# A change to a kernel

A Trainium2 kernel in raw Bass. Each change is traced through the code before it is run; then its result is given, and at the end why.

## The inputs

From the reference program:

~~~python
kernel_name = 'mk_audio_tower_d1_tok_audfeat512_r4_2a58a2'
~~~

The reference program's inputs, by name, type and shape:

~~~text
x: float32 [128, 750, 32]
L0_tok_W: float32 [512, 128]
L0_tok_b: float32 [128]
L0_attn_Wq: float32 [8, 128, 64]
L0_attn_Wk: float32 [8, 128, 64]
L0_attn_Wv: float32 [8, 128, 128]
L0_attn_Wlt: float32 [1024, 128]
L0_ffn_Wr: float32 [128, 8]
L0_ffn_br: float32 [8]
L0_ffn_W1: float32 [8, 128, 512]
L0_ffn_b1: float32 [8, 512]
L0_ffn_W2: float32 [8, 512, 128]
L0_ffn_b2: float32 [8, 128]
~~~

## The kernel

This version passes the check below. Parts that the changes do not touch are left out, as marked.

~~~python
from contextlib import ExitStack
import concourse.bass as bass
from concourse import mybir
ALU = mybir.AluOpType
ACT = mybir.ActivationFunctionType
F32 = mybir.dt.float32
F32R = mybir.dt.float32r
I32 = mybir.dt.int32
AX_X = mybir.AxisListType.X
P = 128
B, L, FEAT = 128, 750, 32
PATCH, STRIDE = 16, 8
S = (L - PATCH) // STRIDE + 1
D = 128
# ... lines 15 to 31 left out
RT = CT // P
# ... lines 33 to 38 left out
ROWW = D + 2
TT = 512
TR = TT // P
# ... lines 42 to 46 left out
CEIL = -(-SPARE * TR * ROWW // D)
# ... lines 48 to 60 left out
XRING = 6
# ... lines 62 to 66 left out
UNROLLED = 4 * XRING
# ... lines 68 to 74 left out
def at_least(eng, sem, value):
    if isinstance(value, int) and value <= 0:
        return
    eng.wait_ge(sem, value)
# ... lines 79 to 83 left out
def rows_of_tile(n):
    return HT // P if isinstance(n, int) and n in HALF_TILES else TR
def results_sent(n):
    if isinstance(n, int):
        return 16 * sum(rows_of_tile(m) for m in range(n % 2, n + 1, 2))
    return None
SHORT = 16 * HALVES * (TR - HT // P)
# ... lines 91 to 94 left out
def build(nc, x, tok_w, tok_b, wq, wk, wv, wlt, wr, br, w1, b1, w2, b2, out):
# ... lines 96 to 103 left out
    with ExitStack() as ctx, nc.allow_non_contiguous_dma("biases once"):
        def sb(name, shape, dt=F32, stack=ctx):
            return stack.enter_context(nc.sbuf_tensor(name, shape, dt))
        def sem(name):
            return ctx.enter_context(nc.semaphore(name))
# ... lines 109 to 113 left out
        before, wrc = turnw[:, 0:P], turnw[:, D:LW]
# ... lines 115 to 133 left out
        listing.close()
        wlt_h = sb("wlt_h", [P, AC, D], F32R)
        wlt_l = sb("wlt_l", [P, AC, D], F32R)
        wlt_f = sb("wlt_f", [P, AC - HL, D])
        last = ExitStack()
        ywide = sb("ywide", [P, WIDE, RT, D], stack=last)
        last.close()
        w1s = sb("w1s", [D, NE, W1B], F32R)
        loading = ExitStack()
        w2room = sb("w2room", [P, NE, WB], stack=loading)
        loading.close()
        w2s = sb("w2s", [P, NE, WB], F32R)
        w2raw, w2split = (t[:].rearrange("p e (c h d) -> p e c h d", c=FC, h=2) for t in (w2room, w2s))
        b2T = sb("b2T", [D, NE])
        wrs = sb("wrs", [D, NE])
        brs = sb("brs", [P, NE])
        before_r = sb("before_r", [P, P], F32R)
        ones_r = sb("ones_r", [P, P], F32R)
        power = sb("power", [P, GB])
        rank = sb("rank", [P, RT, NE])
        hidden = ExitStack()
        hid_h = sb("hid_h", [P, FC, TT], F32R, stack=hidden)
        hid_l = sb("hid_l", [P, FC, TT], F32R, stack=hidden)
        hidden.close()
        arow0 = sb("arow0", [P, RT, H * D])
        raw = arow0[:].rearrange("p r n -> p (r n)")
        hch0 = sb("hch0", [D, CT])
        first = ExitStack()
        tokw = sb("tokw", [P, 2 * KC, D], stack=first)
        tokb = sb("tokb", [D, 1], stack=first)
        pair_h = sb("pair_h", [D, H, D], F32R, stack=first)
        pair_l = sb("pair_l", [D, H, D], F32R, stack=first)
        wv_h = sb("wv_h", [D, H, D], F32R, stack=first)
        wv_l = sb("wv_l", [D, H, D], F32R, stack=first)
        w1last_b = sb("w1last_b", [P, NE // 2 * FF], stack=first)
        xin = sb("xin", [NROW, 2, GB, ROW], stack=first)
        xT = sb("xT", [P, KC, GB, NROW], stack=first)
        hT = sb("hT", [D, GT], stack=first)
# ... lines 172 to 196 left out
        hP = sb("hP", [D, RT, GT // RT], stack=first)
        w1last_a = w2room[:].rearrange("p e n -> p (e n)")[:, 2 * H * GT:2 * H * GT + NE // 2 * FF]
        w1last = (w1last_a, w1last_b[:])
        wv_raw = val[:].rearrange("d a b h i -> d (a b h i)")[:, 0:H * D].rearrange("d (h f) -> d h f", h=H)
        first.close()
        h1tok = sb("h1tok", [P, NT, D])
        padi = sb("padi", [1, NE], I32)
        whosei = sb("whosei", [1, TILES], I32)
        wherei = sb("wherei", [1, TILES], I32)
        fillers = sb("fillers", [1, 2, 2])
        real = sb("real", [1, 2, 2], I32)
        second = ExitStack()
        arow = [arow0, sb("arow1", [P, RT, H * D], stack=second)]
        hch = [hch0, sb("hch1", [D, CT], stack=second)]
        aT_h = sb("aT_h", [P, TURNS, CT], F32R, stack=second)
        aT_l = sb("aT_l", [P, TURNS, CT], F32R, stack=second)
# ... lines 213 to 223 stand in the diff
        eq = sb("eq", [P, RT, NE], stack=second)
        key = sb("key", [P, RT, NE], stack=second)
        one = sb("one", [P, 2, RT, NE], stack=second)
        mask_line = sb("mask_line", [P, 2 * RT, NE], F32R, stack=second)
        mask = mask_line[:, RT - 1:2 * RT - 1]
        upto = sb("upto", [P, RT, NE], F32R, stack=second)
        place = sb("place", [P, RT, NE], stack=second)
        top = sb("top", [P, 12, RT], stack=second)
        base = sb("base", [P, NE], stack=second)
        seat = sb("seat", [P, 2, RT, NE], stack=second)
        posf = sb("posf", [P, 2, RT], stack=second)
        posi = sb("posi", [P, 2, 2, RT], I32, stack=second)
        trow = sb("trow", [P, 2, 2, RT, ROWW], stack=second)
        blank = sb("blank", [P, 2, TR, ROWW], stack=second)
        spare_rows = h1tok[:, NT - CEIL:NT].rearrange("p n d -> p (n d)")[:, 0:SPARE * TR * ROWW].rearrange(
            "p (k r w) -> p k r w", k=SPARE, r=TR)
# ... lines 240 to 255 left out
        tin = sb("tin", [P, XRING, TR, ROWW], stack=third)
# ... lines 257 to 260 left out
        ytok = sb("ytok", [P, 2, TR, D], stack=third)
        third.close()
        fourth = ExitStack()
        sb("tile_room", [P, 2 * W1B + WRING * WB + XRING * TR * ROWW + 6 * TT + 2 * TR * D], stack=fourth)
        yearly = sb("yearly", [P, 8, RT, D], stack=fourth)
# ... lines 266 to 281 left out
        ws_small, ws_tok, ws_qk, ws_v, ws_lt, ws_1 = (sem(n) for n in (
            "ws_small", "ws_tok", "ws_qk", "ws_v", "ws_lt", "ws_1"))
        ws_2 = [sem(f"ws_2_{e}") for e in range(NE)]
        cs = sem("cs")
        qkT_done, qkT_kept, pair_done, pair_kept = (sem(n) for n in ("qkT_done", "qkT_kept", "pair_done", "pair_kept"))
        split_v, split_lt, high_kept, low_kept, split_c = (sem(n) for n in (
            "split_v", "split_lt", "high_kept", "low_kept", "split_c"))
        ws_b1, ws_last, w1_based, ws_b2 = (sem(n) for n in ("ws_b1", "ws_last", "w1_based", "ws_b2"))
        x_in = [sem("x_in0"), sem("x_in1")]
        hp_kept = sem("hp_kept")
        xT_done, xT_kept, h_done, h_kept, h_out = (sem(n) for n in ("xT_done", "xT_kept", "h_done", "h_kept", "h_out"))
        htok_done, sixes_kept, moments_kept, var_kept, xcent_kept, rstd_kept, xtok_kept = (sem(n) for n in (
            "htok_done", "sixes_kept", "moments_kept", "var_kept", "xcent_kept", "rstd_kept", "xtok_kept"))
        xnT_kept, xnh_kept, xnl_kept, xn_done, xtokh_kept, xtokl_kept = (sem(n) for n in (
            "xnT_kept", "xnh_kept", "xnl_kept", "xn_done", "xtokh_kept", "xtokl_kept"))
        z_done, z_kept = sem("z_done"), sem("z_kept")
        score_done, peak_kept, cent_kept, exp_kept, total_kept, inv_kept = (sem(n) for n in (
            "score_done", "peak_kept", "cent_kept", "exp_kept", "total_kept", "inv_kept"))
        prob_kept, probT_done, probTh_kept, probTl_kept = (sem(n) for n in (
            "prob_kept", "probT_done", "probTh_kept", "probTl_kept"))
        mix_done, mixh_kept, mixl_kept, val_done, val_kept = (sem(n) for n in (
            "mix_done", "mixh_kept", "mixl_kept", "val_done", "val_kept"))
        val_out = [sem("val_out0"), sem("val_out1")]
        a_in = [sem(f"a_in{k}") for k in range(PIECES)]
# ... lines 306 to 315 stand in the diff
        passed, padi_kept, table_set, ready_kept = (sem(n) for n in (
            "passed", "padi_kept", "table_set", "ready_kept"))
        table, pads_in, spares_in = (sem(n) for n in ("table", "pads_in", "spares_in"))
        tile_in = [sem(f"tile_in{i}") for i in range(XRING)]
        w1_in = [sem("w1_in0"), sem("w1_in1")]
        w2_in = [sem(f"w2_in{i}") for i in range(WRING)]
        xt_done, xh_kept, xl_kept = (sem(n) for n in ("xt_done", "xh_kept", "xl_kept"))
        hid_done, hidh_kept, hidl_kept, part_done = (sem(n) for n in ("hid_done", "hidh_kept", "hidl_kept", "part_done"))
        yT_kept, yt_done, ytok_kept = (sem(n) for n in ("yT_kept", "yt_done", "ytok_kept"))
        y_out = [sem("y_out0"), sem("y_out1")]
        low_landed = [sem(f"low_landed{i}") for i in range(-(-NCH // LOWS))]
        high_landed = [sem(f"high_landed{i}") for i in range(-(-NCH // HIGHS))]
        dve_low, dve_sum, pe_low, pe_sum, pe_sum_kept, real_kept, out_sent = (sem(n) for n in (
            "dve_low", "dve_sum", "pe_low", "pe_sum", "pe_sum_kept", "real_kept", "out_sent"))
# ... lines 330 to 336 stand in the diff
            mm(dst, wh, vh, start=start, stop=False)
            mm(dst, wh, vl, start=False, stop=False)
            return mm(dst, wl, vh, start=False, stop=stop)
        def steps_first(eng, step):
            for g in range(WARM):
                for k in range(UN):
                    step(g, k, g // 2, g % 2)
            with eng.Fori(WARM // 2, NG // 2 - 1) as i:
                for q in (0, 1):
                    for k in range(UN):
                        step(2 * i + q, k, i, q)
            for g in (NG - 2, NG - 1):
                for k in range(UN):
                    step(g, k, NG // 2 - 1, g % 2)
            for k in range(LAG_V):
                step(NG, k, NG // 2, 0)
# ... lines 353 to 362 left out
        def tiles(eng, step):
            for n in range(UNROLLED):
                step(n, n // XRING, n % XRING)
            with eng.Fori(UNROLLED // XRING, (TILES - 2) // XRING) as i:
                for q in range(XRING):
                    step(XRING * i + q, i, q)
            for n in range((TILES - 2) // XRING * XRING, TILES + 1):
                step(n, n // XRING, n % XRING)
# ... lines 371 to 392 left out
        def _(sp):
# ... lines 394 to 445 left out
            def chunk(c, i, q, more):
# ... lines 447 to 466 left out
            def load_tile(n, i, q):
                w = P * rows_of_tile(n)
                row = sp.value_load(wherei[0:1, n:n + 1] if isinstance(n, int) else wherei[0:1, bass.ds(n, 1)],
                                    min_val=0, max_val=SORTED_ROWS - w)
                if isinstance(n, int):
                    at_least(sp, y_out[q % 2], results_sent(n - XRING))
                else:
                    sp.wait_ge(y_out[q % 2], 16 * TR * (XRING // 2 * (i - 1) + q // 2 + 1) - SHORT * (1 - q % 2))
                sp.dma_start(tin[:, q, 0:w // P], sorted_dram[bass.ds(row, w), :].rearrange("(p r) w -> p r w", p=P)
                             ).then_inc(tile_in[q], 16)
# ... lines 477 to 490 left out
            def tile(n, i, q):
# ... lines 492 to 508 left out
                else:
                    if isinstance(n, int) and n + 3 == STAR + PAIRED:
                        sp.wait_ge(table, 2)
                    if not isinstance(n, int) or n + 3 < TILES:
                        load_tile(n + 3, i + (q + 3) // XRING, (q + 3) % XRING)
# ... lines 514 to 518 left out
            below_last, sent = ([sp.value_load(real[0:1, k, half:half + 1], min_val=most[half] - 8 * TR * (REST - PAIRED),
# ... lines 520 to 545 left out
        def _(pool):
# ... lines 547 to 562 left out
            const(pool.affine_select(out=before[:], in_=before[:], compare_op=ALU.is_gt, fill=0.0, base=0,
# ... lines 564 to 570 left out
            def scale_prob(g, k):
# ... lines 572 to 575 left out
                nc.gpsimd.tensor_tensor(prob[:, k % 2], expo[:, k % 2],
                                        inv[:, k % 2].unsqueeze(2).to_broadcast([S, HH, S]), ALU.mult).then_inc(prob_kept, 1)
# ... lines 578 to 581 left out
            def scale_xtok(g):
# ... lines 583 to 586 left out
                nc.gpsimd.tensor_tensor(xtok[:], xcent[:], rstdA[:].unsqueeze(2).to_broadcast([S, GB, D]),
                                        ALU.mult).then_inc(xtok_kept, 1)
# ... lines 589 to 652 left out
            for half in (0, 1):
                lay(pool.iota(trow[:, half, :, :, D:D + 1].bitcast(I32), pattern=[[-T, 2], [1, RT]],
                              base=T + (half - 2) * CT, channel_multiplier=RT))
            lay(pool.memset(trow[:, :, :, :, D - 1:D], 1.0))
            lay(pool.memset(blank[:], 0.0))
            lay(pool.memset(spare_rows, 0.0))
            lay(pool.iota(blank[:, :, :, D:D + 1].bitcast(I32), pattern=[[TT, 2], [1, TR]], base=2 * T,
                          channel_multiplier=TR))
            lay(pool.iota(spare_rows[:, :, :, D:D + 1].bitcast(I32), pattern=[[TT, SPARE], [1, TR]], base=2 * T + NE * TT,
                          channel_multiplier=TR))
# ... lines 663 to 688 left out
            def scatter(c, q, first, last, *after):
                pool_waits(*(after if first else ((trow_kept, 2 * c + 2), (posi_kept, c + 1))))
                for choice, r in [(k // RT, k % RT) for k in range(first, last)]:
                    pool.indirect_dma_start(
                        out=sorted_dram, out_offset=bass.IndirectOffsetOnAxis(ap=posi[:, q, choice, r:r + 1], axis=0),
                        in_=trow[:, q, choice, r], in_offset=None).then_inc(scattered[q], 16)
            def chunk(c, i, q, more):
# ... lines 696 to 710 left out
            def tile(n, i, q):
                m = n - 1
                if is_tile(m):
                    b = (q - 1) % XRING
                    pool_waits((tile_in[b], 16 * ((m // XRING if isinstance(m, int) else i - int(q == 0)) + 1)),
                               (ytok_kept, m + 1))
                    for r in range(rows_of_tile(m)):
                        if r in NEXT_LOW and is_tile(n + 1):
                            pool_waits((hidl_kept, FC * (n + 1) + NEXT_LOW[r]))
                        pool.indirect_dma_start(
                            out=y_dram, out_offset=bass.IndirectOffsetOnAxis(ap=tin[:, b, r, D:D + 1].bitcast(I32), axis=0),
# ... lines 722 to 724 left out
        def _(act):
            A = nc.scalar.activation
# ... lines 727 to 730 left out
            def keep_xT(g, c, room=front_ps[1]):
                at_least(act, xT_done, KC * g + c + 1)
                at_least(act, h_done, g)
                A(xT[:, c], room[:, 0:GB * NROW].rearrange("p (b r) -> p b r", b=GB), ACT.Copy).then_inc(xT_kept, 1)
            def keep_h(g):
# ... lines 736 to 738 left out
                A(hT[:], front_ps[0][:, 0:GT], ACT.Identity, bias=tokb[:]).then_inc(h_kept, 1)
            def keep_xnh(g, q):
# ... lines 741 to 743 left out
                A(xn_h[:], front_ps[0][:, 0:GT], ACT.Copy).then_inc(xnh_kept, 1)
            def keep_xnT(g, q):
                at_least(act, xn_done, g + 1)
                at_least(act, score_done, UN * (g - 1))
                A(xnT[:, q], front_ps[0][:, 0:GT], ACT.Copy).then_inc(xnT_kept, 1)
            def keep_z(g, h, room=front_ps[1]):
                at_least(act, z_done, H * g + h + 1)
                at_least(act, score_done, UN * (g - 1) + (h // HH + 1) * GB)
                A(z[:, :, h, :], room[:, 0:GT].rearrange("d (b j) -> d b j", b=GB), ACT.Copy).then_inc(z_kept, 1)
# ... lines 753 to 755 left out
            A(total[:, 0], ones[0:S, 0:HH], ACT.Copy)
# ... lines 757 to 769 left out
            def step(g, k, i, q):
                gt, kt = back(g, k, LAG_TK)
                if exists(gt):
# ... lines 773 to 775 left out
                    A(probT_h[:, kt % 2], probT_ps[kt % 2][0:S, 0:GT].rearrange("j (h i) -> j h i", h=HH),
# ... lines 777 to 782 left out
                if exists(gm):
# ... lines 784 to 787 left out
                    A(mix_h[:, half * HH:(half + 1) * HH, b, :],
                      mix_ps[:, 0:GT].rearrange("d (h i) -> d h i", h=HH), ACT.Copy).then_inc(mixh_kept, 1)
                keep_zs(g, k, Z_MID)
                if exists(g):
# ... lines 792 to 794 left out
                    A(expo[:, k % 2], cent[:, k % 2], ACT.Exp, scale=1.0 / E).then_inc(exp_kept, 1)
                gv, h = back(g, k, LAG_V)
                if exists(gv):
# ... lines 798 to 802 left out
                    A(val[:, half, :, h % HH, :], val_ps[:, 0:GT].rearrange("f (b i) -> f b i", b=GB),
# ... lines 804 to 810 left out
                if j >= 1 and j % 2 == 1 and (j - 1) // 2 < NE:
                    e = (j - 1) // 2
                    act.wait_ge(w1_based, e + 1)
                    A(w1s[:, e, 0:FF], raw[:, e * FF:(e + 1) * FF], ACT.Copy).then_inc(high_kept, 1)
            steps_first(act, step)
            first_part_computed(act)
            def keep_aTh(c, j):
                m = AC * c + j
                at_least(act, aT_done, m + 1)
                at_least(act, proj_done, m - TURNS + 1)
                dst = aT_h[:, j % TURNS] if j < HL else aT_f[:, j - HL]
                A(dst, turn_ps[j % TURNS][:], ACT.Copy).then_inc(aTh_kept, 1)
            def keep_logits(c):
                at_least(act, res_done, c + 1)
                at_least(act, mask_kept, c)
                at_least(act, square_kept, 2 * c)
                A(lgraw[:].rearrange("p (a b) e -> p a b e", a=2), hl_ps[:, :, :, D:LW], ACT.Copy).then_inc(lean_kept, 1)
            def keep_squares(c, q, half):
                at_least(act, lean_kept, c + 1)
                at_least(act, rstd2_kept, c)
                for r in range(RT // 2 * half, RT // 2 * (half + 1)):
# ... lines 832 to 844 stand in the diff
                act.wait_ge(goal_kept, SETUP)
                for r in range(RT // 2 * half, RT // 2 * (half + 1)):
                    ins = A(trow[:, q, :, r, 0:D - 1], tok_ps[r][:, 0:D - 1].unsqueeze(1).to_broadcast([P, 2, D - 1]),
                            ACT.Identity, scale=rstdB[:, q, r:r + 1], bias=shift[:, q, r:r + 1])
                ins.then_inc(trow_kept, 1)
            def keep_res(c, q):
                at_least(act, res_done, c + 1)
                if isinstance(c, int) and c == NE:
# ... lines 853 to 861 stand in the diff
                w = P * rows_of_tile(n)
                A(x_h[:, q % 2, 0:w], xt_ps[:, 0:w], ACT.Copy).then_inc(xh_kept, 1)
            def keep_hid(n, f):
                at_least(act, hid_done, FC * n + f + 1)
                at_least(act, part_done, FC * (n - 1) + f + 1)
                w = P * rows_of_tile(n)
                A(hid_h[:, f, 0:w], hid_ps[f][:, 0:w], ACT.Relu).then_inc(hidh_kept, 1)
            for j in range(AC):
                keep_aTh(0, j)
            def chunk(c, i, q, more):
# ... lines 872 to 879 stand in the diff
                        keep_logits(c)
                        keep_res(c, q)
                    if j in (2, 3):
                        keep_squares(c, q, j - 2)
# ... lines 884 to 898 stand in the diff
            steps_second(act, chunk)
            def keep_yT(m, b, e):
                at_least(act, part_done, FC * (m + 1))
                at_least(act, yt_done, m - 1)
                bias = b2T[:, e:e + 1] if isinstance(e, int) else b2T[:, bass.ds(e, 1)]
                w = P * rows_of_tile(m)
                A(yT[:, b % 2, 0:w], y_ps[b % 2][:, 0:w], ACT.Identity, bias=bias).then_inc(yT_kept, 1)
            act.wait_ge(ws_b2, 16)
            def tile(n, i, q):
                first = isinstance(n, int) and n == 0
                if is_tile(n) and not first:
                    keep_hid(n, 0)
                if isinstance(n, int) and n == 1:
                    act.wait_ge(ready_kept, READY)
                if isinstance(n, int) and n == STAR + 1:
                    act.wait_ge(table, 1)
                if isinstance(n, int) and n == STAR + PAIRED + 1:
                    act.wait_ge(table, 2)
# ... lines 917 to 922 stand in the diff
                    keep_yT(n - 1, (q - 1) % XRING, e)
                if is_tile(n) and not first:
                    keep_hid(n, 2)
                if is_tile(n + 1):
                    keep_x(n + 1, q + 1)
                if is_tile(n):
                    keep_hid(n, 3)
            tiles(act, tile)
            def send(c):
                if c in BY_TENSOR:
                    n = BY_TENSOR.index(c)
                    act.wait_ge(pe_sum, n + 1)
                    A(h1tok[:, c * RT:(c + 1) * RT].rearrange("p r d -> p (r d)"), sum_ps[n % TBANKS][:], ACT.Copy
                      ).then_inc(pe_sum_kept, 1)
                    act.wait_ge(pe_sum_kept, n + 1)
                else:
# ... lines 939 to 945 left out
        def _(dve):
# ... lines 947 to 967 left out
            def keep_var(g):
                dve.wait_ge(moments_kept, g + 1)
                at_least(dve, rstd_kept, g)
                V.tensor_scalar(varA[:].unsqueeze(2), moments[:, :, 1:2], EPS, None, ALU.add).then_inc(var_kept, 1)
            def keep_xcent(g):
                dve.wait_ge(moments_kept, g + 1)
                at_least(dve, xtok_kept, g)
                V.tensor_tensor(xcent[:], front_ps[0][0:S, :].rearrange("t (b d) -> t b d", b=GB),
                                moments[:, :, 0:1].to_broadcast([S, GB, D]), ALU.subtract).then_inc(xcent_kept, 1)
# ... lines 977 to 1007 left out
            def step(g, k, i, q):
                gs, ks = back(g, k, LAG_S)
                if exists(gs):
                    n = UN * gs + ks
                    at_least(dve, exp_kept, n + 1)
                    V.tensor_reduce(total[:, ks % 2], expo[:, ks % 2], AX_X, ALU.add).then_inc(total_kept, 1)
# ... lines 1014 to 1022 left out
                if exists(gs):
# ... lines 1024 to 1026 left out
                    V.reciprocal(inv[:, ks % 2], total[:, ks % 2]).then_inc(inv_kept, 1)
                if exists(g):
# ... lines 1029 to 1031 left out
                    V.tensor_tensor(cent[:, k % 2], sc, peak[:, k % 2].unsqueeze(2).to_broadcast([S, HH, S]),
# ... lines 1033 to 1058 left out
            steps_first(dve, step)
            first_part_computed(dve)
            def keep_aTl(c, j):
                at_least(dve, aTh_kept, AC * c + j + 1)
                at_least(dve, proj_done, AC * c + j - TURNS + 1)
                V.tensor_tensor(aT_l[:, j % TURNS], turn_ps[j % TURNS][:], aT_h[:, j % TURNS].bitcast(F32),
                                ALU.subtract).then_inc(aTl_kept, 1)
            def keep_h1(c, i, q):
                at_least(dve, proj_done, AC * (c + 1))
                if isinstance(c, int):
                    dve.wait_ge(h_in[q], 16 * (c // 2 + 1))
                else:
                    dve.wait_ge(h_in[q], 8 * (c - q + 2))
                at_least(dve, res_done, c - 1)
                V.tensor_tensor(h1[:, q], proj_ps[:], hch[q][:], ALU.add).then_inc(h1_kept, 1)
            def keep_var2(c):
# ... lines 1075 to 1080 stand in the diff
                step_no[0] += 1
                ins.then_inc(route, 1)
                dve.wait_ge(route, NR * c + step_no[0])
            def take_logits(c, q):
                step_no[0] = 0
                at_least(dve, trow_kept, 2 * c - 2)
                at_least(dve, rstd2_kept, c + 1)
                at_least(dve, lean_kept, c + 1)
                V.scalar_tensor_tensor(shift[:, q], lean, D ** 0.5, rstdB[:, q], ALU.mult, ALU.mult).then_inc(shift_kept, 1)
                link(c, V.tensor_tensor(lg[:], lgraw[:, :, 0:NE], wide(rstdB[:, q]), ALU.mult))
                link(c, V.tensor_tensor(lg[:], lg[:], brs[:].unsqueeze(1).to_broadcast([P, RT, NE]), ALU.add))
            def largest(c, which):
                m = top[:, which]
                link(c, V.tensor_reduce(m, lg[:], AX_X, ALU.max))
                link(c, V.tensor_tensor(eq[:], lg[:], wide(m), ALU.is_equal))
            def first_of_equals(c, which):
                kk = top[:, 4 + which]
                link(c, V.tensor_tensor(key[:], eq[:], rank[:], ALU.mult))
                link(c, V.tensor_reduce(kk, key[:], AX_X, ALU.max))
            def mark_first(c):
                link(c, V.tensor_tensor(one[:, 1], rank[:], wide(top[:, 4]), ALU.is_equal))
            def mark_in_order(c):
                step_no[0] += 1
                V.tensor_tensor(top[:, 8], top[:, 4], top[:, 5], ALU.max).then_inc(route, 1)
                link(c, V.tensor_tensor(top[:, 9], top[:, 4], top[:, 5], ALU.min))
                link(c, V.tensor_tensor(one[:], rank[:].unsqueeze(1).to_broadcast([P, 2, RT, NE]),
                                        top[:, 8:10].unsqueeze(3).to_broadcast([P, 2, RT, NE]), ALU.is_equal))
            def without_first(c):
                link(c, V.scalar_tensor_tensor(lg[:], one[:, 1], -3.0e38, lg[:], ALU.mult, ALU.add))
            def chosen(c):
                at_least(dve, count_done, c)
                step_no[0] += 1
                V.tensor_tensor(mask, one[:, 0], one[:, 1], ALU.add).then_inc(route, 1)
                V.tensor_tensor(top[:, 2], top[:, 1], top[:, 0], ALU.subtract).then_inc(gap_kept, 1)
                dve.wait_ge(route, NR * c + step_no[0])
                line = mask_line[:].bitcast(F32)
                windows = bass.AP(tensor=line.tensor, offset=line.offset,
                                  ap=[list(line.ap[0]), [NE, RT], [1, NE], [NE, RT]])
# ... lines 1119 to 1139 stand in the diff
                                        base[:].unsqueeze(1).to_broadcast([P, RT, NE]), ALU.add))
                link(c, V.tensor_tensor(base[:], count_ps[:, 64 + RT * NE:64 + (RT + 1) * NE], base[:], ALU.add))
                link(c, V.tensor_tensor(seat[:], one[:], place[:].unsqueeze(1).to_broadcast([P, 2, RT, NE]), ALU.mult))
                link(c, V.tensor_reduce(posf[:], seat[:], AX_X, ALU.add))
                V.tensor_copy(posi[:, q], posf[:]).then_inc(posi_kept, 1)
            dve.wait_ge(wrc_done, 1)
            V.memset(wrc[:, NE:NE + 1], -(D ** -1.5)).then_inc(wrc_kept, 1)
            V.tensor_copy(wrc[:, 0:NE], count_ps[:, 0:NE]).then_inc(wrc_kept, 1)
            V.tensor_copy(turnw[:, 0:D], ident[:]).then_inc(wrc_kept, 1)
            for j in range(HL):
                keep_aTl(0, j)
            first_part_over(dve)
            V.tensor_scalar(mask_line[:], ident[:, 0:2 * RT * NE].rearrange("p (r e) -> p r e", e=NE), 0.0, None,
                            ALU.mult).then_inc(wrc_kept, 1)
            dve.wait_ge(wrc_kept, 4)
# ... lines 1155 to 1161 left out
            def choose_star():
                dve.wait_ge(table_set, TABLE_SET)
                nxt(V.tensor_reduce(best[:, 0:1], held[:], AX_X, ALU.max))
                nxt(V.tensor_tensor(star[:], held[:], best[:, 0:1].to_broadcast([1, NE]), ALU.is_equal))
                nxt(V.tensor_tensor(star[:], star[:], rank[0:1, 0], ALU.mult))
                nxt(V.tensor_reduce(best[:, 1:2], star[:], AX_X, ALU.max))
                nxt(V.tensor_tensor(star[:], rank[0:1, 0], best[:, 1:2].to_broadcast([1, NE]), ALU.is_equal))
                nxt(V.tensor_scalar(star_who[:], best[:, 1:2].to_broadcast([1, STAR]), -1.0, float(NE), ALU.mult, ALU.add))
                V.tensor_copy(whosei[:, 0:STAR], star_who[:]).then_inc(ready_kept, 1)
                V.scalar_tensor_tensor(wherei[:, 0:STAR], star_who[:], float(ROOM), star_row[:], ALU.mult, ALU.add
                                       ).then_inc(ready_kept, 1)
            def low_x(n, q):
                at_least(dve, xh_kept, n + 1)
                w = P * rows_of_tile(n)
                V.tensor_tensor(x_l[:, q % 2, 0:w], xt_ps[:, 0:w], x_h[:, q % 2, 0:w].bitcast(F32), ALU.subtract
                                ).then_inc(xl_kept, 1)
            def low_hid(n, f):
                at_least(dve, hidh_kept, FC * n + f + 1)
                w = P * rows_of_tile(n)
# ... lines 1181 to 1183 left out
            def chunk(c, i, q, more):
                after_first = not isinstance(c, int) or c > 0
                if more:
                    keep_aTl(c + 1, 0)
                keep_h1(c, i, q)
                for j in range(AC):
                    if j == 4:
                        keep_var2(c)
                    if more and 0 < j < HL:
                        keep_aTl(c + 1, j)
                    if j == 0 and after_first:
                        if isinstance(c, int) and c == NCH - 2:
                            rows_so_far()
                        step_no[0] = CHOSEN
                        weigh(c - 1, 1 - q)
                        rows_of(c - 1, 1 - q)
                        assert step_no[0] == NR, step_no
                    if isinstance(c, int) and 1 <= c <= NE and j == 2:
                        dve.wait_ge(high_kept, NE + c)
                        V.tensor_tensor(w2split[:, c - 1, :, 1], w2raw[:, c - 1, :, 1], w2split[:, c - 1, :, 0].bitcast(F32),
                                        ALU.subtract).then_inc(low_kept, 1)
                    if isinstance(c, int) and c == NCH - 2 and j == 2:
                        choose_star()
# ... lines 1207 to 1212 stand in the diff
                        low_hid(0, 1)
                    if j == 6:
                        first_of_equals(c, 0)
                        mark_first(c)
                        without_first(c)
                        largest(c, 1)
                    if j == AC - 1:
                        first_of_equals(c, 1)
                        mark_in_order(c)
                        chosen(c)
                        if isinstance(c, int) and c == NCH - 2:
                            low_x(0, 0)
                        assert step_no[0] == CHOSEN, step_no
            steps_second(dve, chunk)
            low_hid(0, 2)
            done = [0]
            def then(ins):
                done[0] += 1
                ins.then_inc(route, 1)
                dve.wait_ge(route, NR * NCH + done[0])
            def last_rows():
                step_no[0] = CHOSEN
# ... lines 1235 to 1237 left out
            one_of = lambda a, n: a.to_broadcast([1, n])
            def count_units():
                then(V.tensor_tensor(held[:], base[0:1], ebase[0:1], ALU.subtract))
                then(V.scalar_tensor_tensor(held[:], star[:], -float(STAR * TT), held[:], ALU.mult, ALU.add))
                then(V.tensor_tensor(holds[:], held[:].unsqueeze(2).to_broadcast([1, NE, UNITS]),
                                     thresholds[:].unsqueeze(1).to_broadcast([1, NE, UNITS]), ALU.is_gt))
                then(V.tensor_reduce(units[:], holds[:], AX_X, ALU.add))
                then(V.tensor_reduce(pairs[:], holds[:, :, 1:UNITS:2], AX_X, ALU.add))
                then(V.tensor_scalar(len_line[:, SEGS:SEGS + NE], pairs[:], 2.0, None, ALU.mult))
                then(V.scalar_tensor_tensor(len_line[:, SEGS + NE:2 * SEGS], pairs[:], -2.0, units[:], ALU.mult, ALU.add))
                line = len_line[:]
                windows = bass.AP(tensor=line.tensor, offset=line.offset + 1, ap=[list(line.ap[0]), [1, SEGS], [1, SEGS]])
                then(V.tensor_reduce(seg_end[:], windows, AX_X, ALU.add))
                then(V.scalar_tensor_tensor(seg_start[:, 0:NE], star[:], float(STAR * TT), ebase[0:1], ALU.mult, ALU.add))
                then(V.scalar_tensor_tensor(seg_start[:, NE:SEGS], pairs[:], float(TT), seg_start[:, 0:NE], ALU.mult, ALU.add))
                then(V.tensor_tensor(jump[:], seg_start[:, 1:SEGS + 1], seg_start[:, 0:SEGS], ALU.subtract))
                then(V.scalar_tensor_tensor(jump[:], len_line[:, SEGS:2 * SEGS], -float(HT), jump[:], ALU.mult, ALU.add))
            def share_units():
# ... lines 1256 to 1259 left out
                then(V.tensor_reduce(split[:], few[:], AX_X, ALU.add))
                then(V.scalar_tensor_tensor(whole[:], paired, 0.5, split[:], ALU.mult, ALU.subtract))
                then(V.tensor_scalar(broken[:], split[:], 2.0, None, ALU.mult))
                then(V.tensor_tensor(odd_from[:], paired, odd_by_half[:], ALU.add))
                then(V.tensor_scalar(spare_from[:], total, 6.0, None, ALU.add))
            def units_of_halves():
# ... lines 1266 to 1268 left out
                then(V.scalar_tensor_tensor(o, n, 0.0, one_of(odd_from[:], HALVES), ALU.is_lt, ALU.mult))
                then(V.tensor_tensor(mine, n, o, ALU.add))
                then(V.tensor_tensor(n, n, one_of(broken[:], HALVES), ALU.subtract))
                then(V.scalar_tensor_tensor(o, n, 0.0, one_of(spare_from[:], HALVES), ALU.is_ge, ALU.mult))
                then(V.tensor_tensor(mine, mine, o, ALU.add))
            def units_of_fulls():
                then(V.tensor_tensor(behind[:], full_no[:], one_of(whole[:], FULLS), ALU.subtract))
                then(V.scalar_tensor_tensor(over[:], behind[:], 0.0, one_of(odd_by_half[:], FULLS), ALU.is_ge, ALU.mult))
                then(V.scalar_tensor_tensor(twice[:], full_no[:], 2.0, one_of(broken[:], FULLS), ALU.mult, ALU.add))
                then(V.tensor_tensor(unit[:, 0:PAIRED:2], over[:, 0:HALVES], twice[:, 0:HALVES], ALU.add))
                then(V.tensor_tensor(unit[:, PAIRED:REST], over[:, HALVES:FULLS], twice[:, HALVES:FULLS], ALU.add))
            def list_tiles(a, b):
                shape = [1, b - a, SEGS]
                then(V.tensor_tensor(past[:, a:b], unit[:, a:b].unsqueeze(2).to_broadcast(shape),
                                     seg_end[:].unsqueeze(1).to_broadcast(shape), ALU.is_ge))
                then(V.tensor_tensor(jumps[:, a:b], past[:, a:b], seg_step[:].unsqueeze(1).to_broadcast(shape), ALU.mult))
                then(V.tensor_reduce(ahead[:, a:b], jumps[:, a:b], AX_X, ALU.add))
                then(V.tensor_copy(whosei[:, STAR + a:STAR + b], ahead[:, a:b]))
                then(V.tensor_tensor(jumps[:, a:b], past[:, a:b], jump[:].unsqueeze(1).to_broadcast(shape), ALU.mult))
                then(V.tensor_reduce(ahead[:, a:b], jumps[:, a:b], AX_X, ALU.add))
                then(V.scalar_tensor_tensor(ahead[:, a:b], unit[:, a:b], float(HT), ahead[:, a:b], ALU.mult, ALU.add))
                V.tensor_tensor(wherei[:, STAR + a:STAR + b], ahead[:, a:b], one_of(seg_start[:, 0:1], b - a), ALU.add
                                ).then_inc(table, 1)
            def count_fillers():
                for k, ends in ((0, NE - 2), (1, SEGS - 1)):
                    for half in (0, 1):
                        first = PAIRED + (STAR + PAIRED + half) % 2
                        then(V.tensor_reduce(fillers[:, k, half:half + 1], past[:, first:REST:2, ends], AX_X, ALU.add))
                for k in (0, 1):
                    for half in (0, 1):
                        V.tensor_scalar(real[:, k, half:half + 1], fillers[:, k, half:half + 1], -16.0 * TR,
                                        float(results_sent(TILES - 1 - (TILES - 1 - half) % 2)), ALU.mult, ALU.add
# ... lines 1301 to 1313 stand in the diff
                        low_hid(n, f)
                if is_tile(n + 1):
                    low_x(n + 1, q + 1)
                if is_tile(n - 1):
                    weigh_y(n - 1, (q - 1) % XRING)
                if is_tile(n):
                    low_hid(n, 3)
                if isinstance(n, int) and n == 0:
                    last_rows()
                    count_units()
                if isinstance(n, int) and n == 1:
                    share_units()
                    units_of_halves()
                    units_of_fulls()
                if isinstance(n, int) and n == 2:
                    list_tiles(0, PAIRED)
# ... lines 1330 to 1334 left out
            def add_low(n, c):
                dve.wait_ge(low_landed[c // LOWS], landed_with(c, LOWS))
                res = h1tok[:, c * RT:(c + 1) * RT]
                V.tensor_tensor(res, res, low_in[c], ALU.add).then_inc(dve_low, 1)
            def add_high(n, c):
# ... lines 1340 to 1342 left out
                V.tensor_tensor(res, res, high_in[c], ALU.add).then_inc(dve_sum, 1)
# ... lines 1344 to 1349 left out
        def _(pe):
# ... lines 1351 to 1501 left out
            def turn_h(c, q):
                at_least(pe, h1_kept, c + 1)
                at_least(pe, trow_kept, 2 * c)
# ... lines 1505 to 1508 left out
            def count(c):
                at_least(pe, mask_kept, c + 1)
# ... lines 1511 to 1514 left out
                ins.then_inc(count_done, 1)
            def turn_tile(n, i, q):
                at_least(pe, tile_in[q % XRING], 16 * (i + q // XRING + 1))
                at_least(pe, xl_kept, n)
                for r in range(rows_of_tile(n)):
                    ins = nc.tensor.transpose(xt_ps[:, r * P:(r + 1) * P], tin[:, q % XRING, r, 0:D], ident[:])
                ins.then_inc(xt_done, 1)
            def first_layer(n, i, q, f):
                b = q % 2
                if f == 0:
                    at_least(pe, xl_kept, n + 1)
                    at_least(pe, w1_in[b], 16 * (XRING // 2 * i + q // 2 + 1))
                at_least(pe, hidl_kept, FC * (n - 1) + f + 1)
                if isinstance(n, int) and n == 0 and f == 3:
                    pe.wait_ge(trow_kept, 2 * NCH)
                w = P * rows_of_tile(n)
                high, low = (w1t[:, b, half * FF + f * P:half * FF + (f + 1) * P] for half in (0, 1))
                three(hid_ps[f][:, 0:w], high, low, x_h[:, b, 0:w], x_l[:, b, 0:w], True, True).then_inc(hid_done, 1)
            mm(count_ps[:, 0:NE], center[:], wrs[:], start=True, stop=True).then_inc(wrc_done, 1)
# ... lines 1534 to 1540 left out
            def chunk(c, i, q, more):
                for j in range(AC + LAG_P):
                    if more and LAG_P <= j < AC:
                        turn_a(c + 1, j, 1 - q)
                    if not more and j == 0:
# ... lines 1546 to 1548 left out
                    if not more and j == 1:
# ... lines 1550 to 1552 left out
                    if not more and j in (3, 4):
                        first_layer(0, 0, 0, j - 2)
                    if more and j >= LAG_P:
                        project(c + 1, j - LAG_P)
                    if more and j >= AC and (not isinstance(c, int) or c + 2 < NCH):
                        turn_a(c + 2, j - AC, q)
            pe.wait_ge(wrc_kept, 4)
            steps_second(pe, chunk)
            def second_layer(n, i, q, f):
                b = q % 2
                if f == 0:
                    at_least(pe, yT_kept, n - 1)
                    at_least(pe, w2_in[q % WRING], 16 * (XRING // WRING * i + q // WRING + 1))
                at_least(pe, hidl_kept, FC * n + f + 1)
                if isinstance(n, int) and n == 1 and f == 0:
                    pe.wait_ge(posi_kept, NCH)
                w = P * rows_of_tile(n)
                high, low = (w2t[:, q % WRING, (2 * f + half) * D:(2 * f + half + 1) * D] for half in (0, 1))
                three(y_ps[b][:, 0:w], high, low, hid_h[:, f, 0:w], hid_l[:, f, 0:w], f == 0, f == FC - 1).then_inc(part_done, 1)
            def turn_y(m, b):
                at_least(pe, yT_kept, m + 1)
                at_least(pe, ytok_kept, m)
                if isinstance(m, int) and m == 0:
                    pe.wait_ge(res_kept, NCH)
                    pe.wait_ge(trow_kept, 2 * NCH)
                for r in range(rows_of_tile(m)):
                    ins = nc.tensor.transpose(yt_ps[:, r * D:(r + 1) * D], yT[:, b, r * P:(r + 1) * P], ident[:])
                ins.then_inc(yt_done, 1)
            def tile(n, i, q):
                now, past_i, past_q = is_tile(n), i if q else i - 1, (q - 1) % XRING
# ... lines 1583 to 1644 left out
~~~

## The check

Each version is built for the chip and then run in the instruction-level simulator with its race detector on. The run must end, and the outputs must be finite and agree with the reference within bounds. A version can fail by a data race, a semaphore race, a deadlock, NaN or inf, wrong values, a read of memory that it has not written, or a refusal by the build. The simulator fills memory that was never written with NaN and refuses most reads of bytes that still belong to an earlier tile. The race detector takes semaphore waits and drains, with what follows from them, as order. Queue order serves between TensorE's matmuls and transposes, except in the row-tile case below; on another engine it does not order a compute instruction's write after an earlier compute instruction's read, whatever the distance. It also counts as data races, when nothing orders them, two engines on one PSUM bank and 32-partition quadrant, reads included; two matmuls from different row tiles of one tiling mode into one bank and quadrant; and two Pool instructions in which different Q7 cores both read or both write the same 16 partitions, the cores being counted from each operand's start partition. A wait on an engine's compute instruction covers its earlier compute instructions. Most reads of SBUF or PSUM bytes last written under another tensor's name are refused, padding included.

## Change 1, to the kernel above

~~~diff
--- before.py
+++ after.py
@@ -213,11 +213,12 @@
         aT_f = sb("aT_f", [P, AC - HL, CT], stack=second)
         h1 = sb("h1", [D, 2, CT], stack=second)
         square = sb("square", [P, RT, D], stack=second)
-        sb("behind_tiles", [P, 1068], stack=second)
+        sb("behind_tiles", [P, 1060], stack=second)
         lgraw = sb("lgraw", [P, RT, NE + 1], stack=second)
         lean = lgraw[:, :, NE]
         varB = sb("varB", [P, RT], stack=second)
-        lnvar = sb("lnvar", [P, RT], stack=second)
+        devB = sb("devB", [P, RT], stack=second)
+        gate = sb("gate", [P, 2, TR], stack=second)
         rstdB = sb("rstdB", [P, 2, RT], stack=second)
         shift = sb("shift", [P, 2, RT], stack=second)
         lg = sb("lg", [P, RT, NE], stack=second)
@@ -306,10 +307,10 @@
         h_in = [sem("h_in0"), sem("h_in1")]
         aT_done, aTh_kept, aTl_kept, proj_done, h1_kept = (sem(n) for n in (
             "aT_done", "aTh_kept", "aTl_kept", "proj_done", "h1_kept"))
-        wrc_done, wrc_kept, lean_kept, square_kept, var2_kept, lnvar_kept, rstd2_kept, shift_kept = (sem(n) for n in (
-            "wrc_done", "wrc_kept", "lean_kept", "square_kept", "var2_kept", "lnvar_kept", "rstd2_kept", "shift_kept"))
-        route, mask_kept, gap_kept, gapexp_kept, count_done, posi_kept = (sem(n) for n in (
-            "route", "mask_kept", "gap_kept", "gapexp_kept", "count_done", "posi_kept"))
+        wrc_done, wrc_kept, lean_kept, square_kept, var2_kept, dev2_kept, rstd2_kept, shift_kept = (sem(n) for n in (
+            "wrc_done", "wrc_kept", "lean_kept", "square_kept", "var2_kept", "dev2_kept", "rstd2_kept", "shift_kept"))
+        route, mask_kept, gap_kept, gate_kept, count_done, posi_kept = (sem(n) for n in (
+            "route", "mask_kept", "gap_kept", "gate_kept", "count_done", "posi_kept"))
         trow_kept, res_done, res_kept, goal_kept = (sem(n) for n in (
             "trow_kept", "res_done", "res_kept", "goal_kept"))
         scattered = [sem("scattered0"), sem("scattered1")]
@@ -330,7 +331,7 @@
         Z_FIRST = {6: 9, 7: 11}
         Z_MID = {2: 5, 3: 7, 5: 8}
         Z_THEN = {1: 4, 2: 6, 6: 10}
-        NR = 25
+        NR = 22
         block = ctx.enter_context(nc.Block())
         mm = nc.tensor.matmul
         def three(dst, wh, wl, vh, vl, start, stop):
@@ -832,13 +833,6 @@
                     ins = A(square[:, r], tok_ps[r], ACT.Square, scale=D ** -0.5, bias=lean[:, r:r + 1],
                             accum_out=varB[:, r:r + 1])
                 ins.then_inc(square_kept, 1)
-            def keep_lnvar(c):
-                at_least(act, var2_kept, c + 1)
-                A(lnvar[:], varB[:], ACT.Ln).then_inc(lnvar_kept, 1)
-            def keep_rstd2(c, q):
-                at_least(act, lnvar_kept, c + 1)
-                at_least(act, mask_kept, c - 1)
-                A(rstdB[:, q], lnvar[:], ACT.Exp, scale=-0.5).then_inc(rstd2_kept, 1)
             def keep_trow(c, q, half):
                 at_least(act, shift_kept, c + 1)
                 at_least(act, scattered[q], 16 * 2 * RT * (c // 2) if isinstance(c, int) else 8 * 2 * RT * (c - q))
@@ -853,9 +847,16 @@
                     act.wait_ge(spares_in, 16 * SPARE)
                 dst = h1tok[:, c * RT:(c + 1) * RT] if isinstance(c, int) else h1tok[:, bass.ds(c * RT, RT)]
                 A(dst.rearrange("p (a b) d -> p a b d", a=2), hl_ps[:, :, :, 0:D], ACT.Copy).then_inc(res_kept, 1)
-            def keep_gapexp(c):
-                at_least(act, gap_kept, c + 1)
-                A(top[:, 3], top[:, 2], ACT.Exp).then_inc(gapexp_kept, 1)
+            def keep_dev2(c):
+                at_least(act, var2_kept, c + 1)
+                at_least(act, rstd2_kept, c)
+                A(devB[:], varB[:], ACT.Sqrt).then_inc(dev2_kept, 1)
+            def keep_gate(m, i, q):
+                b = (q - 1) % XRING
+                at_least(act, tile_in[b], 16 * ((m // XRING if isinstance(m, int) else i - int(q == 0)) + 1))
+                at_least(act, ytok_kept, m - 1)
+                k = rows_of_tile(m)
+                A(gate[:, b % 2, 0:k], tin[:, b, 0:k, D + 1], ACT.Sigmoid).then_inc(gate_kept, 1)
             def keep_x(n, q):
                 at_least(act, xt_done, n + 1)
                 at_least(act, hid_done, FC * (n - 1))
@@ -872,8 +873,6 @@
                 for j in range(AC):
                     if more:
                         keep_aTh(c + 1, j)
-                    if j == 0 and (not isinstance(c, int) or c > 0):
-                        keep_gapexp(c - 1)
                     if not more and j == 0:
                         keep_x(0, 0)
                     if j == 1:
@@ -884,15 +883,12 @@
                         if not more:
                             keep_hid(0, j - 2)
                     if j == 4:
-                        keep_lnvar(c)
-                        keep_rstd2(c, q)
+                        keep_dev2(c)
                     if j == AC - 1:
                         keep_trow(c, q, 0)
                         if not more:
                             keep_hid(0, 2)
                         keep_trow(c, q, 1)
-                        if not more:
-                            keep_gapexp(c)
                     if isinstance(c, int) and 1 <= c <= NE and j == 0:
                         act.wait_ge(ws_2[c - 1], 16)
                         A(w2split[:, c - 1, :, 0], w2raw[:, c - 1, :, 1], ACT.Copy).then_inc(high_kept, 1)
@@ -917,6 +913,7 @@
                 if is_tile(n - 1):
                     e = act.value_load(whosei[0:1, n - 1:n] if isinstance(n, int) else whosei[0:1, bass.ds(n - 1, 1)],
                                        min_val=0, max_val=NE - 1)
+                    keep_gate(n - 1, i, q)
                 if is_tile(n) and not first:
                     keep_hid(n, 1)
                 if is_tile(n - 1):
@@ -1075,6 +1072,10 @@
                 at_least(dve, square_kept, 2 * c + 2)
                 at_least(dve, rstd2_kept, c)
                 V.tensor_scalar(varB[:], varB[:], EPS, None, ALU.add).then_inc(var2_kept, 1)
+            def keep_rstd2(c, q):
+                at_least(dve, dev2_kept, c + 1)
+                at_least(dve, trow_kept, 2 * c - 2)
+                V.reciprocal(rstdB[:, q], devB[:]).then_inc(rstd2_kept, 1)
             step_no = [0]
             wide = lambda a: a.unsqueeze(2).to_broadcast([P, RT, NE])
             def link(c, ins):
@@ -1119,21 +1120,16 @@
                 with nc.allow_low_precision("whole numbers up to 4"):
                     V.tensor_reduce(upto[:], windows, AX_X, ALU.add).then_inc(mask_kept, 1)
             def weigh(c, q):
-                at_least(dve, gapexp_kept, c + 1)
+                at_least(dve, gap_kept, c + 1)
                 at_least(dve, scattered[q], 16 * 2 * RT * (c // 2) if isinstance(c, int) else 8 * 2 * RT * (c - q))
                 dve.wait_ge(goal_kept, SETUP)
-                both = [P, 2, RT]
                 mine = trow[:, q, :, :, D:D + 1].bitcast(I32)
-                step_no[0] += 2
-                V.tensor_tensor(top[:, 10], top[:, 4], top[:, 5], ALU.is_gt).then_inc(route, 1)
-                V.tensor_tensor(top[:, 11], top[:, 5], top[:, 4], ALU.is_gt).then_inc(route, 1)
-                link(c, V.tensor_scalar(top[:, 6], top[:, 3], 1.0, None, ALU.add))
-                step_no[0] += 1
-                V.reciprocal(top[:, 7], top[:, 6]).then_inc(route, 1)
+                gaps = trow[:, q, :, :, D + 1:D + 2].rearrange("p k r o -> p k (r o)")
+                link(c, V.tensor_tensor(top[:, 10], top[:, 4], top[:, 5], ALU.is_gt))
                 V.tensor_scalar(mine, mine, 2 * CT, None, ALU.add)
-                link(c, V.tensor_tensor(top[:, 8:10], top[:, 10:12], top[:, 3].unsqueeze(1).to_broadcast(both), ALU.max))
-                V.tensor_tensor(trow[:, q, :, :, D + 1:D + 2].rearrange("p k r o -> p k (r o)"), top[:, 8:10],
-                                top[:, 7].unsqueeze(1).to_broadcast(both), ALU.mult)
+                link(c, V.tensor_scalar(top[:, 11], top[:, 10], -2.0, 1.0, ALU.mult, ALU.add))
+                V.tensor_tensor(gaps[:, 0], top[:, 11], top[:, 2], ALU.mult)
+                V.scalar_tensor_tensor(gaps[:, 1], top[:, 11], -1.0, top[:, 2], ALU.mult, ALU.mult)
             def rows_of(c, q):
                 at_least(dve, count_done, c + 1)
                 link(c, V.tensor_tensor(place[:], count_ps[:, 64:64 + RT * NE].rearrange("p (r e) -> p r e", r=RT),
@@ -1207,6 +1203,7 @@
                     if j == 5:
                         if not more:
                             low_hid(0, 0)
+                        keep_rstd2(c, q)
                         take_logits(c, q)
                         largest(c, 0)
                     if not more and j == 6:
@@ -1301,13 +1298,14 @@
                                         ).then_inc(real_kept, 1)
             def weigh_y(m, b):
                 at_least(dve, yt_done, m + 1)
+                at_least(dve, gate_kept, m + 1)
                 if isinstance(m, int):
                     at_least(dve, y_out[b % 2], results_sent(m - 2))
                 else:
                     dve.wait_ge(y_out[b % 2], 8 * TR * (m - b % 2) - SHORT * (1 - b % 2))
                 k = rows_of_tile(m)
                 V.tensor_tensor(ytok[:, b % 2, 0:k], yt_ps[:, 0:k * D].rearrange("p (r d) -> p r d", r=k),
-                                tin[:, b, 0:k, D + 1:D + 2].to_broadcast([P, k, D]), ALU.mult).then_inc(ytok_kept, 1)
+                                gate[:, b % 2, 0:k].unsqueeze(2).to_broadcast([P, k, D]), ALU.mult).then_inc(ytok_kept, 1)
             def tile(n, i, q):
                 if is_tile(n) and not (isinstance(n, int) and n == 0):
                     for f in (0, 1, 2):
~~~

### Trace

1. Hunks in order.
- Layout: `behind_tiles` goes from 1068 to 1060 floats. `lnvar` leaves; `devB` [P,RT] and `gate` [P,2,TR] arrive on stack `second`.
- Semaphores: `lnvar_kept` becomes `dev2_kept`, `gapexp_kept` becomes `gate_kept`. `NR` goes from 25 to 22.
- ACT: `keep_lnvar`, `keep_rstd2` and `keep_gapexp` leave. `keep_dev2` (Sqrt) and `keep_gate` (Sigmoid of `tin[..., D + 1]`) arrive, with their calls.
- DVE: `keep_rstd2` by reciprocal at j == 5. `weigh` writes signed gaps into `trow`. `weigh_y` reads `gate` instead of `tin`.

2. Does `NR` = 22 match the links? The old `weigh` counted 2, then a link, then 1, then a link: 5. The new one has two links. 25 - 3 = 22, and `assert step_no[0] == NR` agrees. The remaining unincremented writes to `gaps` and `mine` precede the `rows_of` links and `posi_kept`. The Pool `scatter` waits for that, and a wait on an instruction covers the earlier ones.

3. Are the weights the same? `top[:, 2]` is second minus first, so at most 0. With key 4 > key 5, `top[:, 10]` = 1 and `top[:, 11]` = -1. Choice 0 then gets -top2, whose sigmoid is 1/(1+exp(top2)), the first expert's weight. Choice 1 gets +top2. With the keys reversed, both signs swap. `mark_in_order` puts the larger key at choice 0, which agrees. Filler rows carry 0, hence gate 0.5 instead of weight 0, but their row numbers start at 2T, beyond the real result rows. Values hold.

4. Chunk chain. For c = 0: squares, `square_kept` 2, `keep_var2`, `var2_kept` 1, ACT Sqrt, `dev2_kept` 1, DVE reciprocal, `rstd2_kept` 1, then `take_logits` waits c + 1 = 1. No cycle appears. For c = 5, `keep_rstd2` writes `rstdB[:, 1]`, last read by ACT in `keep_trow(3)`. `trow_kept` >= 8 covers chunks 0 to 3. The earlier DVE readers are behind route waits. `devB` is rewritten only after `rstd2_kept` >= c. `varB` is rewritten by squares only after `rstd2_kept` >= c, and that follows the Sqrt of chunk c - 1. The ordering closes.

5. `top[:, 2]` is written with `gap_kept` in `chosen`. `weigh` waits `gap_kept` >= c + 1. The next write, in `chosen(c+1)`, follows many route waits. Dropping the exponential with its `gapexp_kept` waits leaves nothing exposed.

6. Tile loop. At n = 1, `keep_gate(0, 0, 1)` has b = 0, waits `tile_in[0]` >= 16 and writes `gate[:, 0]`. `weigh_y(0)` waits `gate_kept` >= 1. At m = 7, b = 1, it waits `tile_in[1]` >= 32 and `ytok_kept` >= 6, which covers `weigh_y(5)`, the last reader of slot 1. At a looped q = 0, b = 5 and the trip count uses i - 1, giving 16·i. Reloading `tin` waits on `y_out`, which follows `ytok_kept`, which follows `gate_kept`. Slots and counts are right. Sqrt and Sigmoid are ScalarE functions, and SBUF operands are legal for both engines.

7. Stack space. Growth is 8 floats for `gate` and RT for `devB`; relief is 8 from the pad and RT from `lnvar`. The net is zero, and `rstdB` keeps its address.

8. Who else owns the bytes of `gate`? It is the first member of `second` read and written throughout the tile loop, while `third` and `fourth` reuse that area. `tile_room` is `2 * W1B + WRING * WB + XRING * TR * ROWW + 6 * TT + 2 * TR * D`. With W1B = WB = 1024, TR = 4, ROWW = 130 and WRING = 3 (inferred) this is 2048 + 3072 + 3120 + 3072 + 1024 = 12336 floats. The second stack up to the old `lgraw`, with RT = 4, H = 8, TURNS = 4 and AC - HL = 2 (inferred from uses), is 4096 + 512 + 4096 + 1024 + 1024 + 512 + 1068 = 12332. The pad therefore sets the routing buffers at the end of the tile area.

9. By sizes alone, before any alignment of the starts, in the new layout `lgraw` starts at 12324, `varB` at 12360, `devB` at 12364, and `gate` spans 12368 to 12376. That is behind `ytok`, so the tile buffers do not touch it. The first floats of `lgraw` meet the tail of `ytok` slot 1, first written at tile 1, after `lgraw` is dead.

10. `fourth` places `yearly` = [P, 8, RT, D], 4096 floats, directly behind `tile_room`: 12336 to 16432. `gate` lies inside it, near the start of `yearly[:, 0]`. With other values for the hidden constants, any place shortly behind the tiles still falls within these 4096 floats.

11. When is `yearly` filled? Placing it behind a reserved `tile_room` serves only if it is loaded while tile buffers are live. SP reads `below_last, sent` from `real`. `below_last` counts results with tiles of the last segment's kind subtracted, so it is met before all tiles are done. Low-choice rows never belong to the last expert, so they can be fetched then. The loads at lines 520 to 545 are left out; the printed names and layout show an early load.

12. Does anything order such a load after the last gates? SP leaves its tile loads at `n + 3 < TILES`, so it runs ahead. A wait on `y_out` at `below_last` covers only the earlier tiles' `weigh_y`. For the final tiles, `keep_gate` waits `tile_in` and `ytok_kept`, neither of which concerns the `yearly` load. In the old code the weight came from `tin`, inside `tile_room`, and the routing buffers under `yearly` were dead. Now a DMA write meets ACT writes and DVE reads with no semaphore between them.

13. Weighing: arithmetic, counts and handshakes close. The exposed place is `gate` under `yearly`. Unordered accesses should be reported as a data race, ahead of a read of foreign bytes or wrong weights. The doubt is in the unseen issue lines and constants. The forecast is a data race on `gate`.

Verdict before the run: it fails with a data race (chance of passing: 27 in 100).

### Result

The version failed with a data race.

~~~text
RaceCondition: Single-core race (core 0)
WRITE(yearly) without proper synchronization with prior op READ(gate) which is DVE instruction #3159, but this WRITE is only synchronized with DVE instructions through #3155. The current op is SDMA packets on HWDGE queue of SP (qSPDynamicHW) engines 0,1,2,3,4,5,6,7,8,9,10,11,12,13,14,15 (#420 on engine 0).
Prior Instruction I-10557 : DVE TensorTensor wait:S[y_out1]>=1536 out=[dt.float32@ytok_set+512:[[1024, 128], [1, 512]]] in=[dt.float32@pair_ps_set+512:[[1024, 128], [1, 512]], dt.float32@gate_set+4:[[8, 128], [1, 4], [0, 128]]] op=AluOpType.mult  update:S[ytok_kept]++1
Current Instruction I-2422 :  SP DMACopy wait:S[y_out1]>=R[SP_tmp_load_real_2393] out=[dt.float32@yearly_set:[[4096, 128], [1, 512]]] in=[dt.float32@y_scratch_set+1507328:[[512, 128], [1, 512]]] queue=qSPDynamicHW mode=Copy oob_is_err=True cce_op=AluOpType.bypass single_packet=False ant_dge_precooked=True  update:S[low_landed0]+=16
~~~

## Trying a fix

Steps 10 and 12 found this. `I-10557` is `weigh_y` reading `gate_set+4`, slot 1. `I-2422` fills `yearly_set`, ordered only through DVE #3155, not #3159. The gates need bytes whose reload already waits for `weigh_y`: the weight column of `tin`, rewritten in place, as before inside `tile_room`.

~~~diff
--- before.py
+++ after.py
@@ -214,10 +214,9 @@
         h1 = sb("h1", [D, 2, CT], stack=second)
         square = sb("square", [P, RT, D], stack=second)
-        sb("behind_tiles", [P, 1060], stack=second)
+        sb("behind_tiles", [P, 1068], stack=second)
         lgraw = sb("lgraw", [P, RT, NE + 1], stack=second)
         lean = lgraw[:, :, NE]
         varB = sb("varB", [P, RT], stack=second)
         devB = sb("devB", [P, RT], stack=second)
-        gate = sb("gate", [P, 2, TR], stack=second)
         rstdB = sb("rstdB", [P, 2, RT], stack=second)
         shift = sb("shift", [P, 2, RT], stack=second)
@@ -855,7 +854,6 @@
                 b = (q - 1) % XRING
                 at_least(act, tile_in[b], 16 * ((m // XRING if isinstance(m, int) else i - int(q == 0)) + 1))
-                at_least(act, ytok_kept, m - 1)
                 k = rows_of_tile(m)
-                A(gate[:, b % 2, 0:k], tin[:, b, 0:k, D + 1], ACT.Sigmoid).then_inc(gate_kept, 1)
+                A(tin[:, b, 0:k, D + 1], tin[:, b, 0:k, D + 1], ACT.Sigmoid).then_inc(gate_kept, 1)
             def keep_x(n, q):
                 at_least(act, xt_done, n + 1)
@@ -1306,5 +1304,5 @@
                 k = rows_of_tile(m)
                 V.tensor_tensor(ytok[:, b % 2, 0:k], yt_ps[:, 0:k * D].rearrange("p (r d) -> p r d", r=k),
-                                gate[:, b % 2, 0:k].unsqueeze(2).to_broadcast([P, k, D]), ALU.mult).then_inc(ytok_kept, 1)
+                                tin[:, b, 0:k, D + 1:D + 2].to_broadcast([P, k, D]), ALU.mult).then_inc(ytok_kept, 1)
             def tile(n, i, q):
                 if is_tile(n) and not (isinstance(n, int) and n == 0):
~~~

`tile_in` orders the load before the sigmoid, `gate_kept` orders it before `weigh_y`, and `y_out` holds back the reload. The transposes read columns 0 to D - 1 and the result scatter reads column D, so neither meets column D + 1. With `gate` gone and the pad at 1068 the old layout returns. What remains is a later fault that the race hid, or the accuracy of the new formulas; both look unlikely. Chance of passing: 88 in 100.

The patched version passed the check.

The run confirms that `gate` under `yearly` was the fault: with the sigmoid written in place into `tin`, the check passes; the patched version was not run on a chip. The patch cures the fault and adds no order. It gives up the separate double-buffered gates and the wait on `ytok_kept`, which only guarded their reuse. The return of the pad to 1068 was not tested alone. That `tin` lies inside `tile_room` is read from the size expression, since some declarations of `third` are left out.

## Why change 1 failed

A write needs an order against every other access to the same bytes; that rule comes from the check and the message. Before the change the multiply read its weight from `tin`, inside `tile_room`, so an early load into `yearly` met only routing buffers already finished with. SP's early wait was sound for that layout and stays.

A chip could be harmed too: the DMA can replace gates by expert results before the multiply has read them. The Trainium skill's page "DMA: Bandwidth & Descriptors" says that DMA engines do not wait on semaphores and that any such wait happens on the issuing sequencer before dispatch, so only SP's own wait could hold the load back.

The trace in hindsight. The forecast was right, by the true cause. Steps 10 to 12 decided it. One phrase in step 12 is too broad: "with no semaphore between them". SP does wait on `y_out1`, and that orders earlier DVE instructions; the count is too low to cover DVE #3159. Step 12 also names ACT writes; the message names only the DVE read.

The sums of sizes recount correctly, before any alignment of the starts: 12336 for `tile_room`, 12332 up to the old `lgraw`, 12368 up to `gate`. They rest on inferred `W1B`, `WB`, `WRING`, `H`, `TURNS`, `AC - HL` and `NE`, so the message confirms the conflict, not the offset. `RT` = 4 was inferred too, and the message's row of 4096 floats for `yearly` (8 x `RT` x 128) confirms it. Step 11 guessed the load from left-out lines; the result settles it: y_scratch offset 1507328 over 128 is row 11776, equal to `B` times `S` (128 x 92), the first choice-0 row.

To carry over. When a value starts to be kept in a new buffer for longer than its stack neighbours, check every later tensor that reuses that region, and whether its earliest write is ordered after the new buffer's last use.
